# A change to a kernel

A Trainium2 kernel in raw Bass for eight cores. Each change is traced through the code before it is run; then its result is given, and at the end why.

## The inputs

From the reference program:

~~~python
kernel_name = 'mk_decoder_preln_d2_seqx_r8_15be74'
~~~

The reference program's inputs, by name, type and shape, before any split over the cores:

~~~text
x: float32 [4, 256, 256]
ctx_1024: float32 [4, 256, 128]
L0_attn_w_q: float32 [256, 256]
L0_attn_w_k: float32 [256, 256]
L0_attn_w_v: float32 [256, 256]
L0_attn_w_o: float32 [256, 256]
L0_xattn_in_proj_w: float32 [256, 128]
L0_xattn_conv_w: float32 [256, 1, 4]
L0_xattn_conv_b: float32 [256]
L0_xattn_x_proj_w: float32 [40, 256]
L0_xattn_dt_proj_w: float32 [256, 8]
L0_xattn_dt_proj_b: float32 [256]
L0_xattn_A_log: float32 [256, 16]
L0_xattn_D: float32 [256]
L0_ffn_c_fc: float32 [256, 1024]
L0_ffn_c_proj: float32 [256, 1024]
L1_attn_key: float32 [2, 256, 256]
L1_attn_value: float32 [2, 256, 256]
L1_attn_Wqkv: float32 [768, 256]
L1_attn_Wproj: float32 [256, 256]
L1_attn_bproj: float32 [256]
L1_xattn_Wq: float32 [256, 2048]
L1_xattn_Wk: float32 [128, 2048]
L1_xattn_Wv: float32 [128, 2048]
L1_xattn_Wo: float32 [2048, 256]
L1_xattn_gq: float32 [128]
L1_xattn_gk: float32 [128]
L1_ffn_wg: float32 [32, 256]
L1_ffn_w1: float32 [32, 256, 96]
L1_ffn_v1: float32 [32, 256, 96]
L1_ffn_w2: float32 [32, 96, 256]
~~~

## The kernel

This version passes the check below. Parts that the changes do not touch are left out, as marked.

~~~python
from contextlib import ExitStack
import concourse.bass as bass
from concourse import mybir
F32 = mybir.dt.float32
BF16 = mybir.dt.bfloat16
I32 = mybir.dt.int32
F32R = mybir.dt.float32r
ALU = mybir.AluOpType
ACT = mybir.ActivationFunctionType
AX = mybir.AxisListType
P = 128
B, S, D = 4, 256, 256
T = B * S // P
KD = D // P
TOK = B * S
CD = 128
H, HD = 16, 16
NS, DR, TAPS = 16, 8, 4
CSEG = S + TAPS - 1
F = 1024
KF = F // P
NCORES = 8
OH = H // B
OW = OH * HD
WAC = 3 * OW
XH, XD = 16, 128
XW = XH * XD
E, EF, TOPK = 32, 96, 8
GE = 4
NG = E // GE
GW = GE * EF
GT = GW // P
EPS = 1e-5
SBANKS = (0, 1)
DECAY_BANKS = (3, 6)
PAIRS = P // (2 * HD)
WO_BANKS = (4, 5, 0, 1)
GATED_BANKS = (0, 1, 4, 5)
CONTEXT_BANKS = ((6, 7), (2, 3))
# ... lines 40 to 45 stand in the diff
ROOT_FACTOR = ROOT_PART ** 5 * 3 / 8
NEG = -1e30
CPC = TAPS + 3 + NS
CREDIT = 4
class Own:
    def __init__(self, eng, sem):
        self.eng, self.sem, self.n = eng, sem, 0
    def __call__(self, ins):
        ins.then_inc(self.sem, 1)
        self.n += 1
        self.eng.wait_ge(self.sem, self.n)
def decoder(nc, a, out, b_scratch):
    with ExitStack() as ctx:
        def sb(name, shape, dt=F32):
# ... lines 60 to 62 left out
        bank = [ctx.enter_context(nc.psum_tensor(f"bank{i}", [P, 512], F32)) for i in range(8)]
# ... lines 64 to 76 left out
        mv = sb("mv", [P, T, 2])
        nv = sb("nv", [P, T])
        ny = sb("ny", [P, T])
        nt = sb("nt", [P, T])
# ... lines 81 to 83 left out
        QK = sb("QK", [P, 2, KD, TOK])
        QT, KT = QK[:, 0], QK[:, 1]
        ATTN = sb("ATTN", [P, 4224])
        V = ATTN[:, 0:2176].rearrange("p (t h d) -> p t h d", t=T, h=H)
# ... lines 88 to 91 left out
        rden = sb("rden", [P, 2, H])
# ... lines 93 to 102 left out
        CTXP = sb("CTXP", [P, B * CSEG])
        CTX = CTXP.rearrange("p (b l) -> p b l", b=B)
        CF = sb("CF", [P, KD, F])
        CPT = sb("CPT", [P, KF, D], BF16)
# ... lines 107 to 125 left out
        QS = CPT[:].rearrange("p k n -> p (k n)").bitcast(F32)[:, 0:B * P].rearrange("p (b q) -> p b q", b=B)
        ATO = sb("ATO", [P, B * OH, HD])
# ... lines 128 to 130 left out
        rdo = sb("rdo", [P, B * OH])
        VV = ATTN[:, 0:2 * XW].rearrange("p (t n) -> p t n", t=2)
        WKV = QK[:].rearrange("p a k n -> p (a k n)").rearrange("p (w n) -> p w n", w=2)
        KTC = QK[:].rearrange("p a k n -> p (a k n)").rearrange("p (h s) -> p h s", h=XH)
# ... lines 135 to 137 left out
        QO = X[:].rearrange("p t e -> p (t e)").rearrange("p (h b q) -> p h b q", h=OH, b=B)
# ... lines 139 to 156 left out
        CP = shared("CP", [P, KF, D])
# ... lines 158 to 163 left out
        inw = shared("inw", [P, KD, CD])
# ... lines 165 to 179 left out
        CFR = shared("CFR", [P, KD, F], F32R)
# ... lines 181 to 193 left out
        W2 = [w.rearrange("p (i e) -> p i e", e=D) for w in (W2A[:], CF[:].rearrange("p k n -> p (k n)"), KRAW[1])]
        together = (("inw", "pch_xpw"), ("own", "dtw"), ("wa", "wp", "bp", "gqk_wg"), ("we5", "we6"), ("w2_1", "w2_2"))
        group = {n: g for g in together for n in g}
        first = {n: group.get(n, (n,))[0] for n in a}
        whole = {n: 16 * len(group.get(n, (n,))) for n in a}
        load_sems = {n: sem(f"load_{n}") for n in a if first[n] == n}
        load = {n: load_sems[first[n]] for n in a}
# ... lines 201 to 204 left out
        def ev(name):
            if name not in names:
                names[name] = sem(name)
            return names[name]
# ... lines 209 to 213 left out
        def _(sp):
            def get(name, dst):
                sp.dma_start(dst, a[name]).then_inc(load[name], 16)
            get("inw", inw[:])
            get("pch_xpw", pch_xpw[:])
            get("x", X[:])
            get("ctxT", CTX[:, :, TAPS - 1:])
            get("w0", W0.rearrange("p k n -> p (k n)").rearrange("p (j k o) -> p j k o", j=4, k=KD))
            get("own", own_[:])
            get("dtw", dtw[3 * 2 * NS:, :])
            get("cf", CF[:])
            get("cp", CP[:])
            get("wa", WA[:])
            get("wp", WP[:])
            get("bp", bp[:])
            get("gqk_wg", gqk_wg[:])
            sp.wait_ge(ev("xd"), 2)
            sp.dma_start(b_scratch, XR[0:NS, :]).then_inc(ev("b_saved"), 16)
            sp.wait_ge(ev("b_saved"), 16)
            for n in range(NS):
                if n == 1:
                    sp.wait_ge(ev("dt_sum"), KD)
                if n >= len(BROWS):
# ... lines 237 to 244 stand in the diff
            get("wo", WO)
            sp.wait_ge(ev("pj_mm"), T)
            get("we4", WE[4])
            sp.wait_ge(ev("xn_t"), 8)
            get("we5", WE[5])
            get("we6", WE[6])
            sp.wait_ge(ev("kv_mm3"), 2)
            sp.wait_ge(ev("q_mm3"), 2)
            for g in range(4):
                get("we%d" % g, WE[g])
            get("w2_0", W2[0])
            sp.wait_ge(ev("s_mm3"), 8)
            get("we7", WE[7])
            sp.wait_ge(ev("kt_mm"), XH // 2)
            get("w2_1", W2[1])
            get("w2_2", W2[2])
            for name in load:
                sp.wait_ge(load[name], whole[name])
            sp.wait_ge(ev("x_final"), 1)
            sp.dma_start(out, XO[:]).then_inc(ev("stored"), 16)
            sp.wait_ge(ev("stored"), 16)
        @block.gpsimd
        def _(pool):
            own = Own(pool, own_p)
            pool.sem_inc(ev("y_acc"), CREDIT)
# ... lines 270 to 286 left out
            pool.wait_ge(load["inw"], whole["inw"])
            pool.wait_ge(load["pch_xpw"], whole["pch_xpw"])
# ... lines 289 to 294 left out
            def root(n, y, v):
                pool.wait_ge(ev("var"), n)
                pool.tensor_tensor(y, v, mhalf[:, 0:v.shape[-1]], ALU.pow).then_inc(ev("root"), 1)
            own(pool.memset(BC[:], 0.0))
            own(pool.tensor_tensor(comb[:], identf[:, 0:2 * NS], identf[:, 2 * NS:4 * NS], ALU.add))
            own(pool.tensor_tensor(comb[:], comb[:], identf[:, 4 * NS:6 * NS], ALU.add))
# ... lines 301 to 304 left out
            for j in range(4):
                pool.tensor_scalar(T2f[:, j * KD * D:(j + 1) * KD * D], W0f[:, j * KD * D:(j + 1) * KD * D],
                                   sw[:, j:j + 1], MAGIC, ALU.mult, ALU.add).then_inc(ev("w0_scaled"), 1)
# ... lines 308 to 313 left out
            for j in range(4):
                pool.tensor_scalar(W0T[:, j].rearrange("p k o -> p (k o)"), T2f[:, j * KD * D:(j + 1) * KD * D], -MAGIC,
                                   1.0, ALU.add, ALU.mult).then_inc(ev("w0t"), 1)
            pool.wait_ge(load["own"], whole["own"])
            for c in range(2):
                cs = slice(c * 512, c * 512 + 512)
# ... lines 320 to 328 left out
            def scan_inputs(m):
                n, half = m // 2, slice(m % 2 * 512, m % 2 * 512 + 512)
                pool.wait_ge(ev("b_row%d" % (n % len(BROWS))), 16 * (n // len(BROWS) + 1))
                if m >= 2:
                    pool.wait_ge(ev("scan"), CREDIT + 2 * (m - 2) + KD)
                pool.tensor_tensor(DBU[m % 2], DTU[:, :, half],
                                   BROWS[n % len(BROWS)][:, half].unsqueeze(1).broadcast_to([P, KD, 512]), ALU.mult
                                   ).then_inc(ev("dbu"), 1)
            def sum_states(m):
                pool.wait_ge(ev("cm"), CREDIT + m + 1)
                pool.wait_ge(ev("y_acc"), CREDIT + m)
                ys = Y[:, :, m % 2 * 512:m % 2 * 512 + 512]
                pool.tensor_tensor(ys, ys, PROD[:, m % 2].rearrange("p (k b) l -> p k (b l)", k=KD), ALU.add
                                   ).then_inc(ev("y_acc"), 1)
            pool.wait_ge(ev("dt_sum"), KD)
            half = slice(TOK // 2, TOK)
            pool.tensor_tensor(DTU[:, 0, half], DT[:, 0, half], U[:, 0, half], ALU.mult).then_inc(ev("dt_ready"), 1)
# ... lines 346 to 354 left out
            lo, hi = slice(0, T // 2), slice(T // 2, T)
            root(1, ny[:, lo], nv[:, lo])
            root(2, ny[:, hi], nv[:, hi])
            root(3, ny[:, lo], nv[:, lo])
            root(4, ny[:, hi], nv[:, hi])
            for i in range(T):
# ... lines 361 to 364 left out
                pool.tensor_scalar(QZ[:, i % 2, :], SQ[:, i % 2, :], -MAGIC, 1.0, ALU.add, ALU.mult
                                   ).then_inc(ev("qz"), 1)
                pool.wait_ge(ev("norm_root"), 1)
                t, q = i // 4, i % 4
                keys = KRAW[t][:, q * 512:q * 512 + 512].rearrange("p (h d) -> p h d", h=4)
                norms = rk[:, t * XH + 4 * q:t * XH + 4 * q + 4].unsqueeze(2).broadcast_to([P, 4, XD])
                pool.tensor_tensor(keys, keys, norms, ALU.mult).then_inc(ev("kn"), 1)
                if i == 5:
                    pool.wait_ge(ev("w_hi"), 1)
                    pool.tensor_tensor(WA2[1][:], WA[:], WA2[0][:].bitcast(F32), ALU.subtract).then_inc(ev("w_lo"), 1)
            root(5, ny[:, lo], nv[:, lo])
            root(6, ny[:, hi], nv[:, hi])
            root(7, ny[:, 0:1], nv[:, 0:1])
            root(8, ny[:, 0:1], nv[:, 0:1])
        @block.scalar
# ... lines 380 to 385 stand in the diff
            act.wait_ge(load["w0"], whole["w0"])
            for j in range(4):
                act.activation(U.rearrange("p k n -> p (k n)")[:, j * KD * D:(j + 1) * KD * D],
                               W0f[:, j * KD * D:(j + 1) * KD * D],
                               ACT.Abs, accum_out=absW[:, j:j + 1]).then_inc(ev("abs_w"), 1)
            act.wait_ge(ev("abs_w"), 4)
            act.wait_ge(load["cf"], whole["cf"])
            act.activation(U.rearrange("p k n -> p (k n)"), CF[:].rearrange("p k n -> p (k n)"), ACT.Abs,
                           accum_out=absW[:, 4:5]).then_inc(ev("abs_w"), 1)
            act.wait_ge(ev("abs_w"), 5)
            act.wait_ge(load["cp"], whole["cp"])
            act.activation(U.rearrange("p k n -> p (k n)"), CP[:].rearrange("p k n -> p (k n)"), ACT.Abs,
                           accum_out=absW[:, 5:6]).then_inc(ev("abs_w"), 1)
            act.wait_ge(ev("abs_w"), 6)
            for c in range(2):
                for k in range(KD):
                    act.wait_ge(ev("conv_mm"), 2 * c + k + 1)
                    act.activation(U[:, k, c * 512:c * 512 + 512], bank[4 + 2 * c + k][:], ACT.Silu,
# ... lines 404 to 410 left out
                for k in range(KD):
                    act.wait_ge(ev("dt_mm"), 2 * c + k + 1)
                    act.activation(T1[:, k, c * 512:c * 512 + 512], bank[5 + 2 * c - k][:], ACT.Abs,
                                   bias=pch[:, k, TAPS + 2:TAPS + 3]).then_inc(ev("dt_abs"), 1)
            act.wait_ge(ev("xq"), T)
            x_rows(0)
            act.wait_ge(ev("xq_t"), 1)
            act.activation(XQT[:, 0, :], bank[0][:].bitcast(BF16), ACT.Copy).then_inc(ev("xqt"), 1)
            x_rows(1)
            magnitudes(0)
            for c in range(2):
                act.wait_ge(ev("sbc_mm"), c + 1)
                act.activation(SBC[:, c * 512:c * 512 + 512], bank[2 + c][:], ACT.Copy).then_inc(ev("sbc"), 1)
# ... lines 424 to 429 stand in the diff
                act.wait_ge(ev("qk_mm0"), 4 + i + 1)
# ... lines 431 to 438 stand in the diff
                    t = 2 * i + j
                    ins = act.activation(V[:, t, :, 0:HD], bank[2 + i][:, j * D:(j + 1) * D].rearrange(
                        "p (h d) -> p h d", h=H), ACT.Copy, scale=co[:, t:t + 1])
                ins.then_inc(ev("v_out0"), 1)
            def exponentials(b, u):
                g, nk = H * b + u, 1 + u % 2
                act.wait_ge(ev("mx0"), g + 1)
                act.wait_ge(ev("t_mm0"), CREDIT + g - 1)
                sbank = bank[SBANKS[u % len(SBANKS)]]
                for j in range(2):
                    ins = act.activation(PR[:, u % 2, j, 0:nk * P], sbank[:, j * S:j * S + nk * P], ACT.Exp,
                                         bias=mx[:, u % 4, j:j + 1])
                ins.then_inc(ev("exp0"), 1)
            def probs_out(b, u):
                g, nk = H * b + u, 1 + u % 2
                act.wait_ge(ev("t_mm0"), CREDIT + g + 1)
                act.wait_ge(ev("o_mm0"), CREDIT + g - 1)
                act.activation(PT[:, u % 2, :, 0:nk, :], bank[2][:].rearrange(
                    "p (j k q) -> p j k q", j=2, k=2)[:, :, 0:nk, :], ACT.Copy).then_inc(ev("pt0"), 1)
            def decay(m):
                half = slice(m % 2 * 512, m % 2 * 512 + 512)
                for k in range(KD):
                    act.wait_ge(ev("scan"), CREDIT + 2 * m + k - 1)
                    act.activation(DECAY[k][:].rearrange("p (b l) -> p b l", b=2)[:, :, 1:],
                                   DT[:, k, half].rearrange("p (b l) -> p b l", b=2)[:, :, 1:],
                                   ACT.Exp, scale=A2[:, k, m // 2:m // 2 + 1]).then_inc(ev("da"), 1)
# ... lines 465 to 471 left out
            def key_rows(n):
                b, hp = n // (H // 2), n % (H // 2)
                if n % (H // 2 * 2) == 0:
                    act.wait_ge(ev("k_out"), 2 + b)
                if n >= PAIRS:
                    act.wait_ge(ev("s_mm0"), CREDIT + 2 * (n - PAIRS) + 2)
                act.activation(KM[:, hp % PAIRS, :], KT[:, hp // PAIRS, b * S:(b + 1) * S], ACT.Copy,
                               scale=own_[:, 8 + hp % PAIRS:9 + hp % PAIRS]).then_inc(ev("km"), 1)
            key_rows(0)
            key_rows(1)
            act.wait_ge(ev("a_neg"), 1)
            act.wait_ge(ev("dt_ready"), 2)
            decay(0)
            for g in range(H * B):
                exponentials(g // H, g % H)
                if g >= 1:
                    probs_out((g - 1) // H, (g - 1) % H)
                if g % 2 == 0 and g // 2 + 2 < H // 2 * B:
                    key_rows(g // 2 + 2)
                if g % 2 == 0 and g:
# ... lines 492 to 498 stand in the diff
                               ).then_inc(ev("ck_out"), 1)
                act.wait_ge(ev("ck_out"), u + 1)
                for j in range(4):
                    h = 4 * q + j
                    ins = act.activation(sqj[:, j % 2, j // 2 * XD:(j // 2 + 1) * XD], KRAW[t][:, h * XD:(h + 1) * XD],
# ... lines 504 to 521 stand in the diff
                act.wait_ge(ev("ln1"), half + 1)
# ... lines 523 to 532 stand in the diff
                    act.wait_ge(ev("xn_t"), 4 * (L - 2) + n + 1)
                    act.activation(XN2[0][:, n % 2, n // 2 * 512:n // 2 * 512 + 512], bank[XN_BANKS[L][n]][:], ACT.Copy
                                   ).then_inc(ev("xn_hi"), 1)
            act.wait_ge(ev("gated"), B)
            for u in range(4, 7):
                context(u)
            high(2, 0)
            context(7)
            for i in range(T + 2):
                if i == 3:
                    act.wait_ge(load["wa"], whole["wa"])
                    act.activation(WA2[0][:], WA[:], ACT.Copy).then_inc(ev("w_hi"), 1)
                if i < T:
                    act.wait_ge(ev("fc_mm"), i + 1)
                    if i >= 2:
                        act.wait_ge(ev("qz"), i - 1)
                    for c in range(2):
                        ins = act.activation(RL[:, i % 2, c * 512:c * 512 + 512], bank[2 * (i % 2) + c][:], ACT.Relu,
                                             scale=swi[:, 4:5])
                    ins.then_inc(ev("relu"), 1)
                    act.wait_ge(ev("relu"), i + 1)
                    act.activation(SQ[:, i % 2, :], RL[:, i % 2, :], ACT.Square).then_inc(ev("square"), 1)
                    if i == 0:
                        high(2, 1)
                if i >= 2:
                    t = i - 2
                    act.wait_ge(ev("qz_t"), t + 1)
                    if t >= 2:
# ... lines 561 to 566 stand in the diff
                act.activation(KTC[:, 2 * p:2 * p + 2, :].rearrange("p h s -> p (h s)"), bank[KT_BANKS[p]][:], ACT.Copy,
                               scale=g2[:]).then_inc(ev("kt_out"), 1)
            high(3, 0)
            for p in range(XH // 4):
                cross_keys_out(p)
            high(3, 1)
            for c in range(2):
                act.wait_ge(ev("kv_mm3"), c + 1)
                act.activation(KV3[:, c * 512:c * 512 + 512], bank[4 + c][:], ACT.Copy).then_inc(ev("kv_out3"), 1)
            def own_exp(u):
                act.wait_ge(ev("mx3"), u + 1)
                if u >= 2:
                    act.wait_ge(ev("t_mm3"), u - 1)
                for j in range(2):
                    ins = act.activation(PR[:, u % 2, j, :], bank[1 + u % 3][:, j * S:(j + 1) * S], ACT.Exp,
# ... lines 582 to 604 left out
            def cross_exp(p):
# ... lines 606 to 608 left out
                for j in range(2):
                    h = 2 * p + j
                    ins = act.activation(PR[:, p % 2, j, :], bank[(2, 3, 0)[p % 3]][:, j * S:(j + 1) * S], ACT.Exp,
# ... lines 612 to 617 left out
                act.activation(PT[:, p % 2], bank[4 + p % 2][:].rearrange("p (j k q) -> p j k q", j=2, k=2), ACT.Copy
                               ).then_inc(ev("cross_pt"), 1)
            def cross_heads_out(p):
                act.wait_ge(ev("cross_o_mm"), p + 1)
                if p >= 2:
                    act.wait_ge(ev("cross_y_mm"), p - 1)
                act.activation(OT[:, p % 2].rearrange("p j q -> p (j q)"), bank[6 + p % 2][:, 0:2 * P], ACT.Copy
                               ).then_inc(ev("cross_ot"), 1)
            for p in range(XH // 2 + 2):
                if p < XH // 2:
                    cross_exp(p)
                if 1 <= p <= XH // 2:
                    cross_probs_out(p - 1)
                if p >= 2:
# ... lines 632 to 637 stand in the diff
                    act.wait_ge(ev("moe_h"), g - 1)
                act.activation(SG[:, g % 2, :], bank[2 + 2 * (g % 2)][:, 0:GW], ACT.Silu).then_inc(ev("moe_sg"), 1)
            def hidden_out(g):
                act.wait_ge(ev("moe_t_mm"), g + 1)
                if g >= 2:
                    act.wait_ge(ev("moe_y_mm"), g - 1)
                act.activation(HT3[:, g % 2, :], bank[6 + g % 2][:, 0:GW], ACT.Copy).then_inc(ev("moe_ht"), 1)
            for g in range(NG + 1):
                if g < NG:
                    silu(g)
                if g >= 1:
                    hidden_out(g - 1)
        @block.vector
        def _(dve):
            own = Own(dve, own_v)
            def inverse_root(src, mul, add, out_scale, v, y, t, i):
                c = (ROOT_FACTOR * out_scale) ** -2
                own(dve.tensor_scalar(v, src, mul * c, add * c, ALU.mult, ALU.add))
                own(dve.tensor_scalar(i, v.bitcast(I32), 1, None, ALU.arith_shift_right))
                own(dve.tensor_scalar(y.bitcast(I32), i, -1.0, float(ROOT_BITS), ALU.mult, ALU.add))
                own(dve.tensor_tensor(t, y, y, ALU.mult))
                own(dve.scalar_tensor_tensor(t, t, -1.0, v, ALU.mult, ALU.mult))
                own(dve.scalar_tensor_tensor(y, t, ROOT_STEP1, y, ALU.add, ALU.mult))
                own(dve.tensor_tensor(t, y, y, ALU.mult))
                own(dve.scalar_tensor_tensor(t, t, -1.0, v, ALU.mult, ALU.mult))
                own(dve.scalar_tensor_tensor(t, t, ROOT_STEP2[0], t, ALU.add, ALU.mult))
                return dve.scalar_tensor_tensor(y, t, ROOT_STEP2[1], y, ALU.add, ALU.mult)
            def sums(tiles):
                for t in tiles:
                    ins = dve.bn_stats(stats[:, t, :], X[:, t, :])
                own(ins)
                for t in tiles:
                    ins = dve.bn_aggr(mv[:, t, :], stats[:, t, :])
                own(ins)
            def variance(n, v, src):
                dve.tensor_scalar(v, src, EPS, None, ALU.add).then_inc(ev("var"), 1)
                dve.wait_ge(ev("root"), n)
            def deviations(n, tiles):
                ts = slice(tiles[0], tiles[-1] + 1)
                variance(n, nv[:, ts], mv[:, ts, 1])
            def normalise(event, tiles):
                for t in tiles:
                    dve.tensor_scalar(XN[:, t, :], X[:, t, :], mv[:, t, 0:1], ny[:, t:t + 1], ALU.subtract, ALU.mult
                                      ).then_inc(ev(event), 1)
            halves = (range(T // 2), range(T // 2, T))
            def quantise(src):
                own(dve.tensor_reduce(am[:], src[:], AX.X, ALU.max, apply_absolute_value=True))
                own(dve.tensor_scalar(am[:], am[:], EPS, None, ALU.max))
# ... lines 686 to 688 left out
                for t in range(T):
                    ins = dve.tensor_scalar(src[:, t, :], src[:, t, :], sx[:, t:t + 1], MAGIC, ALU.mult, ALU.add)
# ... lines 691 to 697 left out
            for name in ("cm", "scan", "on0"):
                dve.sem_inc(ev(name), CREDIT)
            dve.wait_ge(load["x"], whole["x"])
            sums(range(T))
            own(inverse_root(mv[:, :, 1], 1.0, EPS, 1.0, nv[:], ny[:], nt[:], ni[:]))
            normalise("ln0", range(T))
            dve.wait_ge(ev("mean_mm"), 1)
            own(dve.tensor_scalar(swi[:, 0:4], bank[2][:, 0:4], 1.0 / (D * D), EPS, ALU.mult, ALU.max))
# ... lines 706 to 708 left out
            dve.wait_ge(load["own"], whole["own"])
# ... lines 710 to 714 left out
            def queries(i):
                dve.wait_ge(ev("qk_mm0"), i + 1)
                cs = slice(i // 2 * 512, i // 2 * 512 + 512)
                dve.scalar_tensor_tensor(QT[:, i % 2, cs], bank[i][:], cq[:, 0:1], SBC[:, cs], ALU.mult, ALU.mult
                                         ).then_inc(ev("q_raw"), 1)
            def b_and_c(c):
                cs = slice(c * 512, c * 512 + 512)
                dve.wait_ge(ev("xd"), c + 1)
                own(dve.tensor_copy(BCH[:, cs], XR[0:3 * 2 * NS, cs]))
                own(dve.scalar_tensor_tensor(BCF[:, cs], BCH[:, cs], cpart[:, 0:1], XR[0:3 * 2 * NS, cs],
                                             ALU.mult, ALU.add))
                own(dve.tensor_copy(BCH[:, cs], BCF[:, cs]))
                dve.scalar_tensor_tensor(BC[0:3 * 2 * NS, cs], BCH[:, cs], cpart[:, 1:2], BCF[:, cs], ALU.mult, ALU.add
                                         ).then_inc(ev("bc"), 1)
            def relu(c):
                for k in range(KD):
                    dve.wait_ge(ev("dt_abs"), 2 * c + k + 1)
                    dve.tensor_scalar(DT[:, k, c * 512:c * 512 + 512], bank[5 + 2 * c - k][:],
                                      pch[:, k, TAPS + 2:TAPS + 3], 0.0, ALU.add, ALU.max).then_inc(ev("dt_relu"), 1)
# ... lines 734 to 742 left out
            dve.tensor_scalar(T1, T2, 1.0, 1.0, ALU.add, ALU.subtract).then_inc(ev("dt_round"), 1)
# ... lines 744 to 750 left out
            for k in range(KD):
                ins = dve.tensor_tensor(DT[:, k], DT[:, k], T1[:, k], ALU.add)
            own(ins)
            for k in range(KD):
                dve.wait_ge(ev("dt_ln"), k + 1)
                dve.tensor_tensor(DT[:, k], DT[:, k], T3[:, k], ALU.add).then_inc(ev("dt_sum"), 1)
            dve.wait_ge(ev("dt_sum"), KD)
            half = slice(0, TOK // 2)
            dve.tensor_tensor(DTU[:, 0, half], DT[:, 0, half], U[:, 0, half], ALU.mult)
            dve.tensor_tensor(DTU[:, 1], DT[:, 1], U[:, 1], ALU.mult).then_inc(ev("dt_ready"), 1)
            def maxima(b, u):
                nk = 1 + u % 2
                sbank = bank[SBANKS[u % len(SBANKS)]]
                dve.wait_ge(ev("s_mm0"), CREDIT + H * b + u + 1)
                dve.tensor_reduce(mx[:, u % 4, :], sbank[:].rearrange("p (j k) -> p j k", j=2)[:, :, 0:nk * P],
                                  AX.X, ALU.max, negate=True).then_inc(ev("mx0"), 1)
            def scan(m):
                dve.wait_ge(ev("dbu"), m + 1)
                dve.wait_ge(ev("cm"), CREDIT + m)
                for k in range(KD):
                    dve.wait_ge(ev("da"), 2 * m + k + 1)
                    dve.tensor_tensor_scan(ST[:, k], DECAY[k][:], DBU[m % 2][:, k], 0.0, ALU.mult, ALU.add
                                           ).then_inc(ev("scan"), 1)
            def read_out(m):
                dve.wait_ge(ev("c_mm"), m + 1)
                dve.wait_ge(ev("scan"), CREDIT + 2 * m + KD)
                dve.wait_ge(ev("y_acc"), CREDIT + m - 1)
# ... lines 778 to 780 left out
            def attention_out(b, qt):
                dve.wait_ge(ev("o_mm0"), CREDIT + H * b + H - 1 + qt)
                if b == 0:
                    dve.wait_ge(ev("b_saved"), 16)
                o = bank[4 + qt][:, 0:H * (HD + 1)].rearrange("p (h d) -> p h d", h=H)
                own(dve.reciprocal(rden[:, qt], o[:, :, HD]))
                dve.tensor_tensor(ATT[:, 2 * b + qt, :].rearrange("p (h d) -> p h d", h=H), o[:, :, 0:HD],
                                  rden[:, qt].unsqueeze(2).broadcast_to([P, H, HD]), ALU.mult
                                  ).then_inc(ev("on0"), 1)
            def ahead(g):
                if g < H * B:
                    maxima(g // H, g % H)
            ahead(0)
            ahead(1)
            for m in range(2 * NS):
                ahead(2 * m + 2)
                scan(m)
                if m and 2 * m % H == 0:
                    attention_out(2 * m // H - 1, 0)
                ahead(2 * m + 3)
                read_out(m)
                if m and 2 * m % H == 0:
                    attention_out(2 * m // H - 1, 1)
            dve.wait_ge(ev("mean_mm"), 2)
            own(dve.tensor_scalar(swi[:, 4:6], bank[6][:, 4:6], 1.0 / (D * F), EPS, ALU.mult, ALU.max))
            dve.reciprocal(sw[:, 4:6], swi[:, 4:6]).then_inc(ev("scales"), 1)
            attention_out(B - 1, 0)
            attention_out(B - 1, 1)
            dve.wait_ge(ev("on0"), CREDIT + 2 * B)
# ... lines 810 to 815 stand in the diff
                    for j in range(2):
                        t = 2 * i + j
# ... lines 818 to 828 stand in the diff
            for b in range(B):
                dve.wait_ge(ev("sz"), 2 * b + 2)
                dve.tensor_tensor(gt[:, b], Y[:, :, b * S:(b + 1) * S], zs[:, b], ALU.mult
                                  ).then_inc(ev("gated"), 1)
            def add_gated(batches):
                for b in batches:
                    dve.wait_ge(ev("gated_t"), b + 1)
                    ins = dve.tensor_tensor(X[:, 2 * b:2 * b + 2, :], X[:, 2 * b:2 * b + 2, :],
                                            bank[GATED_BANKS[b]][:].rearrange("p (t e) -> p t e", t=2), ALU.add)
                own(ins)
            def low(L, half):
                for n in (2 * half, 2 * half + 1):
                    part = (slice(None), n % 2, slice(n // 2 * 512, n // 2 * 512 + 512))
                    dve.wait_ge(ev("xn_hi"), 4 * (L - 2) + n + 1)
                    dve.tensor_tensor(XN2[1][part], bank[XN_BANKS[L][n]][:], XN2[0][part].bitcast(F32), ALU.subtract
# ... lines 844 to 852 stand in the diff
            normalise("ln", halves[1])
            def root(src, out_scale, n, dst):
                inverse_root(src, 1.0 / XD, EPS, out_scale, src, dst, nwt[:, 0:n], nwi[:, 0:n]
                             ).then_inc(ev("norm_root"), 1)
            dve.wait_ge(load["gqk_wg"], whole["gqk_wg"])
            dve.tensor_tensor(g2[:], gqk[:, 0:1], gqk[:, 1:2], ALU.mult).then_inc(ev("g2"), 1)
            dve.wait_ge(ev("ssk"), 8)
            root(ssk[:], 1.0, 2 * XH, rk[:])
            for i in range(T + 3):
                if i < T:
                    dve.wait_ge(ev("relu"), i + 1)
                    own(dve.tensor_reduce(rm[:, i:i + 1], RL[:, i % 2, :], AX.X, ALU.max))
                    own(dve.tensor_scalar(rm[:, i:i + 1], rm[:, i:i + 1], rm[:, i:i + 1], EPS, ALU.mult, ALU.max))
# ... lines 866 to 868 left out
                    dve.tensor_scalar(SQ[:, i % 2, :], SQ[:, i % 2, :], rx[:, i:i + 1], MAGIC, ALU.mult, ALU.add
# ... lines 870 to 872 left out
                if i >= 3:
                    t = i - 3
                    if i == T:
                        dve.wait_ge(ev("ffn_out"), T // 2)
                        sums(halves[0])
                    elif i == T + 1:
                        deviations(5, halves[0])
                    elif i == T + 2:
                        normalise("ln", halves[0])
                    dve.wait_ge(ev("qz"), t + 1)
                    dve.wait_ge(ev("pj_mm"), t + 1)
                    dve.scalar_tensor_tensor(X[:, t, :], bank[6 + t % 2][:, 0:D], co2[:, t:t + 1], X[:, t, :],
                                             ALU.mult, ALU.add).then_inc(ev("ffn_out"), 1)
            dve.wait_ge(ev("ffn_out"), T)
            sums(halves[1])
            low(3, 0)
            deviations(6, halves[1])
            normalise("ln", halves[1])
            dve.wait_ge(load["own"], whole["own"])
            own(dve.tensor_scalar(XO[:], X[:, 0, :], own_[:, 0:1], None, ALU.mult))
            dve.scalar_tensor_tensor(XO[:], X[:, 1, :], own_[:, 1:2], XO[:], ALU.mult, ALU.add).then_inc(ev("own_x"), 1)
            dve.wait_ge(ev("own_x"), 1)
            low(3, 1)
            def own_queries(c):
                dve.wait_ge(ev("q_mm3"), c + 1)
                q = bank[6 + c][:].rearrange("p (b h n) -> p b h n", b=2, h=2)
                dst = QS[:, 2 * c:2 * c + 2, :]
                own(dve.tensor_scalar(dst, q[:, :, 0, :], own_[:, 0:1], None, ALU.mult))
                own(dve.scalar_tensor_tensor(dst, q[:, :, 1, :], own_[:, 1:2], dst, ALU.mult, ALU.add))
                for h in range(OH):
                    dve.tensor_scalar(QO[:, h, 2 * c:2 * c + 2], dst, own_[:, 2 + h:3 + h], None, ALU.mult
# ... lines 904 to 917 left out
            o = bank[4][:, 0:B * OH * (HD + 1)].rearrange("p (h d) -> p h d", h=B * OH)
            own(dve.reciprocal(rdo[:], o[:, :, HD]))
            dve.tensor_tensor(ATO[:], o[:, :, 0:HD], rdo[:].unsqueeze(2).broadcast_to([P, B * OH, HD]), ALU.mult
# ... lines 921 to 924 left out
            own(dve.tensor_tensor(XO[:], XO[:], bank[1][:, 0:D], ALU.add))
            def own_layernorm(xt_bank, n):
                own(dve.bn_stats(stats[:, 0, :], XO[:]))
                own(dve.bn_aggr(mv[:, 0, :], stats[:, 0, :]))
                variance(6 + n, nv[:, 0:1], mv[:, 0, 1:2])
                dve.tensor_scalar(XNO[:], XO[:], mv[:, 0, 0:1], ny[:, 0:1], ALU.subtract, ALU.mult
# ... lines 931 to 934 left out
            def query_norms(c):
                heads = slice(c * XH // 2, (c + 1) * XH // 2)
                dve.wait_ge(ev("sq_mm"), 2 * c + 2)
                own(dve.tensor_copy(ssq[:, heads], bank[c][:, heads]))
                root(ssq[:, heads], float(XD) ** -0.5, XH // 2, rs[:, heads])
# ... lines 940 to 962 left out
            own(dve.tensor_tensor(XO[:], XO[:], bank[1][:, 0:D], ALU.add))
# ... lines 964 to 966 left out
            dve.tensor_scalar(GL[:], bank[1][:, 0:E], gm[:, 0:1], None, ALU.add).then_inc(ev("gate_sub"), 1)
            dve.wait_ge(ev("gate_exp"), 1)
            own(dve.tensor_reduce(gm[:, 0:1], GS[:], AX.X, ALU.add))
# ... lines 970 to 974 left out
            own(dve.tensor_reduce(gm[:, 1:2], GS[:], AX.X, ALU.add))
# ... lines 976 to 986 left out
            dve.tensor_tensor(XO[:], XO[:], bank[0][:, 0:D], ALU.add).then_inc(ev("x_final"), 1)
        @block.tensor
        def _(pe):
# ... lines 990 to 995 left out
            for name in ("s_mm0", "t_mm0", "o_mm0"):
                pe.sem_inc(ev(name), CREDIT)
            pe.wait_ge(consts, 1)
            def keep_clock(n, b):
                for _ in range(n):
                    mm(bank[b][:], identb[:], identb[:].unsqueeze(1).broadcast_to([P, 4, P]))
            for k in range(KD):
                keep_clock((8, 1)[k], 3)
# ... lines 1004 to 1007 left out
            keep_clock(3, 3)
            pe.wait_ge(load["ctxT"], whole["ctxT"])
# ... lines 1010 to 1052 left out
            pe.wait_ge(load["dtw"], whole["dtw"])
# ... lines 1054 to 1078 left out
            def scores(b, u):
# ... lines 1080 to 1082 left out
                pe.wait_ge(ev("km"), H // 2 * b + hp + 1)
                if b % 2 == 0 and u == 0:
                    pe.wait_ge(ev("q_out0"), 2 + b)
                pe.wait_ge(ev("exp0"), CREDIT + H * b + u - len(SBANKS) + 1)
# ... lines 1087 to 1091 left out
                ins.then_inc(ev("s_mm0"), 1)
            def transposes(b, u):
                nk = 1 + u % 2
                pe.wait_ge(ev("exp0"), CREDIT + H * b + u + 1)
                pe.wait_ge(ev("pt0"), CREDIT + H * b + u)
# ... lines 1097 to 1101 left out
            def values(b, u):
                hp, qt = u // 2, u % 2
                nk = 1 + qt
                pe.wait_ge(ev("pt0"), CREDIT + H * b + u + 1)
                if hp == 0:
                    pe.wait_ge(ev("on0"), CREDIT + 2 * b - 1 + qt)
# ... lines 1108 to 1112 left out
                ins.then_inc(ev("o_mm0"), 1)
            def c_rows(m):
                pe.wait_ge(ev("cm"), CREDIT + m)
# ... lines 1116 to 1120 left out
            keep_clock(12, 0)
            scores(0, 0)
            scores(0, 1)
            pe.wait_ge(ev("v_out0"), 4)
            keep_clock(12, 2)
            for g in range(H * B):
                if g + 2 < H * B:
                    scores((g + 2) // H, (g + 2) % H)
                transposes(g // H, g % H)
                if g >= 1:
                    values((g - 1) // H, (g - 1) % H)
                if g % 2 == 0 and g:
                    c_rows(g // 2)
            pe.wait_ge(ev("abs_w"), 6)
            pe.wait_ge(ev("scan"), CREDIT + 2 * KD * NS)
# ... lines 1136 to 1157 stand in the diff
                    t = 2 * i + j
                    for k in range(KD):
# ... lines 1160 to 1166 stand in the diff
                pe.wait_ge(ev("gated"), b + 1)
                for l in range(2):
                    for k in range(KD):
                        ins = pe.transpose(bank[GATED_BANKS[b]][:, l * D + k * P:l * D + (k + 1) * P],
                                           gt[:, b, k, l * P:(l + 1) * P], identf[:])
                ins.then_inc(ev("gated_t"), 1)
            def transpose_xn(L, half):
                for k in range(KD):
                    n = 2 * half + k
                    for t in range(4):
                        if k == 0:
                            pe.wait_ge(ev("ln"), T * (L - 2) + 4 * half + t + 1)
                        ins = pe.transpose(bank[XN_BANKS[L][n]][:, t * P:(t + 1) * P],
                                           XN[:, 4 * half + t, k * P:(k + 1) * P], identf[:])
# ... lines 1181 to 1184 left out
            for u in range(4, 7):
                context(u)
            transpose_xn(2, 0)
            context(7)
            pe.wait_ge(ev("ck_out"), 7)
            keep_clock(8, 6)
            pe.wait_ge(ev("ffn_w"), 2)
            for i in range(T + 3):
                if i < T:
# ... lines 1194 to 1197 left out
                    for c in range(2):
                        for k in range(KD):
                            for j in range(2):
                                ins = mm(bank[2 * (i % 2) + c][:], XN2[j][:, k, i * P:(i + 1) * P],
                                         CFR[:, k, c * 512:c * 512 + 512], k + j == 0, k + j == KD)
# ... lines 1203 to 1215 left out
                if i >= 3:
# ... lines 1217 to 1222 left out
                    for k in range(KF):
                        ins = mm(bank[6 + t % 2][:, 0:D], HT[:, t % 2, k, :], CPT[:, k, :], k == 0, k == KF - 1)
# ... lines 1225 to 1242 left out
            for c in range(2):
                split_ready(3, 4 * c)
                for name, first, cols in (("kv_mm3", 4, slice(OW, 3 * OW)), ("q_mm3", 6, slice(0, 2 * OW))):
# ... lines 1246 to 1300 left out
            pe.wait_ge(load["wp"], whole["wp"])
# ... lines 1302 to 1315 left out
            pe.wait_ge(load["wq"], whole["wq"])
# ... lines 1317 to 1379 left out
            pe.wait_ge(load["wo"], whole["wo"])
# ... lines 1381 to 1389 left out
            keep_clock(14, 4)
            own_transpose(2, bank[0])
            pe.wait_ge(load["gqk_wg"], whole["gqk_wg"])
# ... lines 1393 to 1395 left out
            def gate_up(g):
                pe.wait_ge(load["we%d" % g], whole["we%d" % g])
# ... lines 1398 to 1410 left out
            def down(g):
                pe.wait_ge(ev("moe_ht"), g + 1)
                for j in range(GT):
                    i = GT * g + j
                    if i % 8 == 0:
                        pe.wait_ge(load["w2_%d" % (i // 8)], whole["w2_%d" % (i // 8)])
# ... lines 1417 to 1426 left out
                if g >= 1:
                    down(g - 1)
def kernel(**inputs):
    import numpy as np
    import concourse.bacc as bacc
    from concourse.bass_utils import run_bass_kernel_spmd
    v = {k: np.asarray(x) for k, x in inputs.items()}
    def rows(w, tiles):
        return w.reshape(tiles, P, -1).transpose(1, 0, 2)
    w0 = np.stack([rows(v["L0_attn_w_" + j].T, KD) for j in "qkvo"], axis=1)
    chan = np.concatenate([v["L0_xattn_conv_w"][:, 0, :], v["L0_xattn_conv_b"][:, None], v["L0_xattn_D"][:, None],
                           v["L0_xattn_dt_proj_b"][:, None], v["L0_xattn_A_log"]], axis=1)
    xp = v["L0_xattn_x_proj_w"].T
# ... lines 1440 to 1445 stand in the diff
        "pch_xpw": rows(np.concatenate([chan] + 3 * [xp[:, DR:]] + [xp[:, :DR]], axis=1), KD),
        "dtw": v["L0_xattn_dt_proj_w"].T,
        "cf": rows(v["L0_ffn_c_fc"], KD),
        "cp": rows(v["L0_ffn_c_proj"].T, KF),
        "bp": v["L1_attn_bproj"][None, :],
# ... lines 1451 to 1457 stand in the diff
    shared |= {"w2_%d" % i: w2[i] for i in range(3)}
    shared = {n: np.ascontiguousarray(x) for n, x in shared.items()}
    wqkv = v["L1_attn_Wqkv"].reshape(OH, B, 3, HD, D)
    wproj = v["L1_attn_Wproj"].T.reshape(B, OW, D)
    row = np.arange(P)
    pairs = (row[:, None] // (2 * HD) == np.arange(PAIRS)).astype(np.float32)
    cores = []
    for core in range(NCORES):
        batch, half = divmod(core, 2)
        order = [(batch + i) % B for i in range(B)]
        wq, wk, wv = (wqkv[:, batch, j].reshape(OW, D).T for j in range(3))
        own = np.zeros((P, 8), np.float32)
        own[:, half] = 1
# ... lines 1471 to 1474 left out
        cores.append({
            "x": rows(v["x"][order].reshape(TOK, D), T),
            "ctxT": v["ctx_1024"][order].transpose(2, 0, 1),
            "wa": rows(np.concatenate([wq, wk, wv], axis=1), KD),
            "wp": rows(wproj[order].reshape(D, D), KD),
            "own": np.concatenate([own, pairs], axis=1),
        })
    cores = [shared | {n: np.ascontiguousarray(x) for n, x in c.items()} for c in cores]
# ... lines 1483 to 1490 left out
    return np.concatenate([r.results[c]["out_dram"] for c in range(NCORES)]).reshape(B, S, D)
~~~

## The check

Each version is built for the chip and then run in the instruction-level simulator with its race detector on. The run must end, and the outputs must be finite and agree with the reference within bounds. A version can fail by a data race, a semaphore race, a deadlock, NaN or inf, wrong values, a read of memory that it has not written, or a refusal by the build. The simulator fills memory that was never written with NaN and refuses most reads of bytes that still belong to an earlier tile. The race detector takes semaphore waits and drains, with what follows from them, as order. Queue order serves between TensorE's matmuls and transposes, except in the row-tile case below; on another engine it does not order a compute instruction's write after an earlier compute instruction's read, whatever the distance. It also counts as data races, when nothing orders them, two engines on one PSUM bank and 32-partition quadrant, reads included; two matmuls from different row tiles of one tiling mode into one bank and quadrant; and two Pool instructions in which different Q7 cores both read or both write the same 16 partitions, the cores being counted from each operand's start partition. A wait on an engine's compute instruction covers its earlier compute instructions. Most reads of SBUF or PSUM bytes last written under another tensor's name are refused, padding included.

## Change 1, to the kernel above

~~~diff
--- before.py
+++ after.py
@@ -40,6 +40,7 @@
 KT_BANKS = (4, 5, 4, 5, 2, 3, 2, 3)
 XN_BANKS = {2: (0, 1, 6, 7), 3: (0, 1, 2, 3)}
 MAGIC = 1.5 * 2.0 ** 23
+UNITS = ((0, 0), (0, 2), (0, 1), (0, 3), (1, 0), (1, 1), (1, 2), (1, 3))
 ROOT_BITS = 0x5F1FFFF9
 ROOT_STEP1, ROOT_PART = 2.38924456, 0.703952253
 ROOT_STEP2 = (10 / (3 * ROOT_PART ** 2), 5 / ROOT_PART ** 4)
@@ -237,8 +238,10 @@
                     sp.wait_ge(ev("dbu"), 2 * (n - len(BROWS)) + 2)
                 sp.dma_start(BROWS[n % len(BROWS)], b_scratch[n:n + 1, :].broadcast_to([P, TOK])
                              ).then_inc(ev("b_row%d" % (n % len(BROWS))), 16)
-            sp.wait_ge(ev("s_mm0"), CREDIT + 16 * B)
-            get("wkv", WKV)
+            parts = QK[:].rearrange("p a k (b n) -> p (a k) b n", b=B)
+            for name, batches in (("wkv_a", slice(0, B - 1)), ("wkv_b", slice(B - 1, B))):
+                sp.wait_ge(ev("s_mm0"), CREDIT + H * batches.stop)
+                get(name, parts[:, :, batches, :])
             sp.wait_ge(ev("gated_t"), B)
             get("wq", WQ[:])
             sp.wait_ge(ev("qz"), T)
@@ -380,6 +383,7 @@
         def _(act):
             for name in ("exp0", "pt0"):
                 act.sem_inc(ev(name), CREDIT)
+            act.preload_act_table(ACT.Silu)
             for k in range(KD):
                 act.wait_ge(ev("tap_t"), k + 1)
                 act.activation(TAPT[:, k].rearrange("p j n -> p (j n)"), bank[k][:], ACT.Copy).then_inc(ev("tapt"), 1)
@@ -424,6 +428,7 @@
             magnitudes(1)
             act.wait_ge(ev("dt_abs"), 4)
             act.wait_ge(ev("w0t"), 4)
+            act.preload_act_table(ACT.Exp)
             act.activation(T2, T1, ACT.Exp, scale=-1.0).then_inc(ev("dt_exp"), 1)
             act.activation(A2[:], pch[:, :, TAPS + 3:], ACT.Exp).then_inc(ev("a_exp"), 1)
             for i in range(4):
@@ -431,8 +436,10 @@
                 act.activation(KT[:, i % 2, i // 2 * 512:i // 2 * 512 + 512], bank[i][:], ACT.Copy, scale=swi[:, 1:2]
                                ).then_inc(ev("k_raw"), 1)
             act.wait_ge(ev("dt_exp"), 1)
+            act.preload_act_table(ACT.Ln)
             for k in range(KD):
                 act.activation(T3[:, k, :], T2[:, k, :], ACT.Ln, bias=onesf[:, 0:1]).then_inc(ev("dt_ln"), 1)
+            act.preload_act_table(ACT.Exp)
             def values_out(i):
                 act.wait_ge(ev("v_mm0"), i + 1)
                 for j in range(2):
@@ -492,7 +499,7 @@
                     decay(g // 2)
             probs_out(B - 1, H - 1)
             def context(u):
-                t, q = u // 4, u % 4
+                t, q = UNITS[u]
                 act.wait_ge(ev("cv_mm"), u + 1)
                 act.activation(VV[:, t, q * 512:q * 512 + 512], bank[CONTEXT_BANKS[u % 2][1]][:], ACT.Copy)
                 act.activation(KRAW[t][:, q * 512:q * 512 + 512], bank[CONTEXT_BANKS[u % 2][0]][:], ACT.Copy
@@ -504,18 +511,22 @@
                                          ACT.Square, accum_out=ssk[:, t * XH + h:t * XH + h + 1])
                 ins.then_inc(ev("ssk"), 1)
                 act.wait_ge(ev("ssk"), u + 1)
+            act.preload_act_table(ACT.Silu)
+            act.wait_ge(ev("o_mm0"), CREDIT + 16 * B)
+            context(0)
             act.wait_ge(ev("scales"), 2)
             for raw, j in ((CP, 5), (CF, 4)):
                 act.activation(raw[:], raw[:], ACT.Copy, scale=sw[:, j:j + 1], bias=MAGIC).then_inc(ev("ffn_scaled"), 1)
-            act.wait_ge(ev("o_mm0"), CREDIT + 16 * B)
-            context(0)
             act.wait_ge(ev("xq_t"), 3)
             act.activation(XQT[:, 0, :], bank[0][:].bitcast(BF16), ACT.Copy).then_inc(ev("xqt"), 1)
-            for n, (raw, dst) in enumerate(((CP, CPT), (CF, CFR))):
+            context(1)
+            def ternary(n):
+                raw, dst = ((CP, CPT), (CF, CFR))[n]
                 act.wait_ge(ev("ffn_scaled"), n + 1)
                 if n == 1:
                     act.wait_ge(ev("ffn_w"), 1)
                 act.activation(dst[:], raw[:], ACT.Sign, bias=minus_magic[:]).then_inc(ev("ffn_w"), 1)
+            ternary(0)
             def gates(half):
                 if half == 0:
                     act.wait_ge(ev("y_acc"), CREDIT + 32)
@@ -523,10 +534,10 @@
                 for t in range(half * T // 2, (half + 1) * T // 2):
                     act.activation(T2.rearrange("p k n -> p (k n)")[:, t * D:(t + 1) * D], X[:, t, :], ACT.Silu,
                                    scale=ny[:, t:t + 1], bias=nt[:, t:t + 1]).then_inc(ev("sz"), 1)
-            context(1)
             gates(0)
+            ternary(1)
+            gates(1)
             context(2)
-            gates(1)
             context(3)
             def high(L, half):
                 for n in (2 * half, 2 * half + 1):
@@ -561,6 +572,7 @@
                         act.wait_ge(ev("pj_mm"), t - 1)
                     act.activation(HT[:, t % 2].rearrange("p k n -> p (k n)"), bank[4 + t % 2][:].bitcast(BF16),
                                    ACT.Copy).then_inc(ev("ht"), 1)
+            act.preload_act_table(ACT.Exp)
             act.wait_ge(ev("g2"), 1)
             def cross_keys_out(p):
                 act.wait_ge(ev("kt_mm"), p + 1)
@@ -632,6 +644,7 @@
                     cross_heads_out(p - 2)
             act.wait_ge(ev("gate_sub"), 1)
             act.activation(GS[:], GL[:], ACT.Exp).then_inc(ev("gate_exp"), 1)
+            act.preload_act_table(ACT.Silu)
             def silu(g):
                 act.wait_ge(ev("moe_gu_mm"), g + 1)
                 if g >= 2:
@@ -810,6 +823,11 @@
             quantise(ATT)
             own(dve.tensor_scalar(co[:], si[:], swi[:, 3:4], None, ALU.mult))
             xqt_high(4)
+            def shift_rows(half, tiles):
+                ts = slice(tiles[0], tiles[-1] + 1)
+                dve.wait_ge(ev("root"), half + 1)
+                dve.scalar_tensor_tensor(nt[:, ts], mv[:, ts, 0], -1.0, ny[:, ts], ALU.mult, ALU.mult
+                                         ).then_inc(ev("ln1"), 1)
             for tiles in halves:
                 for i in range(tiles[0] // 2, tiles[-1] // 2 + 1):
                     dve.wait_ge(ev("wo_mm"), i + 1)
@@ -818,11 +836,13 @@
                         ins = dve.scalar_tensor_tensor(X[:, t, :], bank[WO_BANKS[i]][:, j * D:(j + 1) * D],
                                                        co[:, t:t + 1], X[:, t, :], ALU.mult, ALU.add)
                 own(ins)
+                if tiles[0]:
+                    shift_rows(0, halves[0])
                 sums(tiles)
-                deviations(1 + tiles[0] // (T // 2), tiles)
                 ts = slice(tiles[0], tiles[-1] + 1)
-                dve.scalar_tensor_tensor(nt[:, ts], mv[:, ts, 0], -1.0, ny[:, ts], ALU.mult, ALU.mult
-                                         ).then_inc(ev("ln1"), 1)
+                dve.tensor_scalar(nv[:, ts], mv[:, ts, 1], EPS, None, ALU.add).then_inc(ev("var"), 1)
+                if tiles[0]:
+                    shift_rows(1, halves[1])
             zs = T2.rearrange("p k n -> p (k n)").rearrange("p (b k l) -> p b k l", b=B, k=KD)
             gt = T1.rearrange("p k n -> p (k n)").rearrange("p (b k l) -> p b k l", b=B, k=KD)
             dve.wait_ge(ev("y_acc"), CREDIT + 32)
@@ -844,9 +864,10 @@
                                       ).then_inc(ev("xn_lo"), 1)
             add_gated(range(B // 2))
             sums(halves[0])
-            deviations(3, halves[0])
+            dve.tensor_scalar(nv[:, 0:T // 2], mv[:, 0:T // 2, 1], EPS, None, ALU.add).then_inc(ev("var"), 1)
+            add_gated(range(B // 2, B))
+            dve.wait_ge(ev("root"), 3)
             normalise("ln", halves[0])
-            add_gated(range(B // 2, B))
             sums(halves[1])
             deviations(4, halves[1])
             low(2, 0)
@@ -1136,22 +1157,25 @@
             mm(bank[6][:, 4:6], onesf[:], absW[:, 4:6]).then_inc(ev("mean_mm"), 1)
             values(B - 1, H - 1)
             def context(u):
-                t, q = u // 4, u % 4
+                t, q = UNITS[u]
                 if u == 0:
+                    pe.wait_ge(load["wkv_a"], whole["wkv_a"])
                     pe.wait_ge(ev("scales"), 2)
                     pe.wait_ge(ev("cm"), CREDIT + 32)
                 elif u > 1:
                     pe.wait_ge(ev("ck_out"), u - 1)
+                if u == 2:
+                    pe.wait_ge(load["wkv_b"], whole["wkv_b"])
                 rows = CTX[:, 0, TAPS - 1 + t * P:TAPS - 1 + (t + 1) * P]
                 for w in range(2):
                     ins = mm(bank[CONTEXT_BANKS[u % 2][w]][:], rows, WKV[:, w, q * 512:q * 512 + 512])
                 ins.then_inc(ev("cv_mm"), 1)
-            pe.wait_ge(load["wkv"], whole["wkv"])
             context(0)
             pe.wait_ge(ev("pt0"), CREDIT + H * B)
-            keep_clock(5, 2)
+            context(1)
+            keep_clock(5, 0)
             transpose_xq(T)
-            keep_clock(4, 2)
+            keep_clock(4, 4)
             pe.wait_ge(ev("xqt"), 4)
             for i in range(4):
                 for j in range(2):
@@ -1160,7 +1184,7 @@
                         ins = mm(bank[WO_BANKS[i]][:, j * D:(j + 1) * D], XQT[:, k, t * P:(t + 1) * P], W0T[:, 3, k, :],
                                  k == 0, k == KD - 1)
                 ins.then_inc(ev("wo_mm"), 1)
-            for u in range(1, 4):
+            for u in range(2, 4):
                 context(u)
             gt = T1.rearrange("p k n -> p (k n)").rearrange("p (b k l) -> p b k l", b=B, k=KD)
             for b in range(B):
@@ -1440,6 +1464,7 @@
     w13 = np.stack([v["L1_ffn_" + j].transpose(1, 0, 2).reshape(KD, P, NG, GW) for j in ("w1", "v1")])
     we = w13.transpose(3, 2, 0, 1, 4)
     w2 = v["L1_ffn_w2"].reshape(3, NG * GT // 3, P, D).transpose(0, 2, 1, 3)
+    wkv = np.stack([v["L1_xattn_Wk"], v["L1_xattn_Wv"]], axis=1).reshape(CD, 2 * KD, B, -1)
     shared = {
         "w0": w0,
         "inw": rows(v["L0_xattn_in_proj_w"], KD),
@@ -1451,7 +1476,8 @@
         "gqk_wg": np.concatenate([v["L1_xattn_gq"][:, None], v["L1_xattn_gk"][:, None],
                                   rows(v["L1_ffn_wg"].T, KD).reshape(P, KD * E)], axis=1),
         "wq": rows(v["L1_xattn_Wq"], KD),
-        "wkv": np.stack([v["L1_xattn_Wk"], v["L1_xattn_Wv"]], axis=1),
+        "wkv_a": wkv[:, :, 0:B - 1],
+        "wkv_b": wkv[:, :, B - 1:],
         "wo": v["L1_xattn_Wo"].reshape(XH, XD, D).transpose(1, 0, 2),
     }
     shared |= {"we%d" % g: we[g] for g in range(NG)}
~~~

### Trace

1. Hunks in order.
- `UNITS` is added: the order of the eight (t, q) context units.
- SP: `wkv` becomes `wkv_a` and `wkv_b`, written into `QK` by batch columns behind `s_mm0` 52 and 68.
- ACT: `preload_act_table` calls are added.
- ACT `context(u)` takes `UNITS[u]`. context(0) moves before the CP/CF scaling, context(1) before `ternary(0)`. `ternary(1)` and gates(1) move before context(2).
- DVE: `shift_rows` defers `nt`; var 3 is incremented before `add_gated(range(B // 2, B))`, and root 3 is awaited after it.
- PE: load waits are split, context(1) moves before the transposes, and `keep_clock` goes from bank 2 to banks 0 and 4.
- Host: `wkv` is reshaped and cut in two.

2. Weight layout. `QK` is [P,2,2,1024], 4096 words. `parts` gives word ak*1024 + b*256 + n. `WKV[:, w, n]` is word w*2048 + n, so ak = 2w + k and column = k*1024 + b*256 + n. The host `reshape(CD, 2 * KD, B, -1)` of [128,2,2048] gives [128,4,4,256], the same split. `wkv_a` is [128,4,3,256] and matches `parts[:, :, 0:3, :]`; `wkv_b` is [128,4,1,256]. Dim 0 alone steps partitions.

3. Does a unit read columns not yet loaded? q=0 is columns 0..511, k=0, batches 0 and 1. q=2 is 1024..1535, k=1, batches 0 and 1. Both lie in `wkv_a`, awaited at u==0. u=2 is (0,1), columns 512..1023, which include batch 3; `if u == 2: pe.wait_ge(load["wkv_b"], ...)` stands before it, and q=3 comes later. Closed. All eight pairs occur once in `UNITS`, so `ssk` and `VV` are filled.

4. Does `wkv_a` overwrite live Q or K? The wait is 4 + 48 = 52, the end of scores for batch 2. Each score waits `km`, so the ACT copies from `KT` for batches 0..2 are finished. `key_rows` waits `k_out` 4 at b=2, and scores(2,0) waits `q_out0` 4, so the writers of the second column half are finished. Batch 3 uses columns 768..1023 of each row, outside the slice. `wkv_b` waits 68, all 64 scores. The score operand lines are left out; `KT[..., b * S:(b + 1) * S]` is printed on the ACT side. The `whole` and `load` entries are built from the names in `a`; `wkv_a` and `wkv_b` are in no group of `together`, so they have one semaphore each.

5. Context(0) on PE. It writes banks 6 and 7. It waits `scales` 2 (the DVE read of bank 6), `cm` 36 and, earlier, `scan` 68. ACT takes context(0) before scaling: is there a cycle? `scales` 2 comes from DVE after `mean_mm` 2, which PE issues before; it does not need `ffn_scaled`. `wkv_a` needs only scores. There is no cycle.

6. Context(1) on PE now follows `pt0` 68. It writes banks 2 and 3. Bank 2 held the probability transposes, last read by `probs_out(B-1, H-1)`, which is the 64th `pt0`: 4 + 64 = 68. Bank 3 is a decay bank, last read by scan; `scan` 68 is awaited. No `ck_out` is needed at u=1, since nothing else occupies the pair.

7. `keep_clock(5, 0)`: bank 0 was read by ACT exponentials and DVE maxima at g=62. `transposes` awaited `exp0` 4+g+1 for every g, and each exponential awaited `mx0`. Ordered. `keep_clock(4, 4)`: DVE attention_out(B-1,0) reads bank 4. PE has run `transpose_xq(T)` first, whose source is ATT as quantised after `dve.wait_ge(ev("on0"), CREDIT + 2 * B)`. Its own waits are left out, but it transposes data that depends on that. Bank 2 is no longer touched by the clock matmuls, so context(1)'s result survives. wo matmul i=0 overwrites bank 4 with the first flag, same engine. Bank 0 for i=2 follows `xqt` 4, which covers the ACT copy.

8. Context(2) on PE: `ck_out` 1 releases banks 6 and 7. The `VV` copy precedes the `ck_out` copy on ACT, and a wait covers earlier instructions. Context(3) waits `ck_out` 2 for banks 2 and 3. context(4) waits 3. On ACT, order 0,1,2,3 equals the `cv_mm` order.

9. ACT wait cycle? context(0), scales, xq_t 3, context(1) (`cv_mm` 2, already issued on PE before the transposes), ternary(0), gates(0) on `ln1` 1 and `y_acc` 36, ternary(1), gates(1) on `ln1` 2. `ln1` 2 needs `wo_mm` 4, which needs `xqt` 4, given before, and Pool roots 1 and 2, which need only `var`. PE's context(2) comes after the wo matmuls and ACT reads it after gates(1). No loop closes.

10. `ternary(1)` is later. Its consumer waits `ffn_w` 2 on PE ahead of the FFN. It still waits `ffn_w` 1 and `ffn_scaled` 2. CF's reload as `w2_1` waits `kt_mm`, long after.

11. DVE deferral. tiles lo: X, own, sums, nv lo, var=1. tiles hi: X, own, shift_rows(0) waits root 1, reads mv lo and ny lo, `ln1`=1; sums(hi); nv hi, var=2; shift_rows(1) waits root 2, `ln1`=2. Pool `root(1)` and `root(2)` need exactly var 1 and 2. mv is own'ed in `sums`. nt lo is written after root 1, before gates(0). All correct.

12. Third root. nv lo is rewritten after root 1 was awaited, so Pool's read is over. Pool then rewrites ny lo on var 3: gates read ny, but all `gated` instructions waited up to `sz` 8 earlier on DVE, and shift_rows' read precedes var 3 by several own waits. `add_gated(hi)` touches X tiles 4..7 while Pool powers nv lo. It waits `gated_t` 3 and 4, which PE issues before context(4). `wait root 3` precedes normalise lo; sums(hi) then writes stats and mv hi only. deviations(4) still gives var 4 and awaits root 4. Closed.

13. VV writes: V occupies ATTN words 0..2175, and `o_mm0` 68 is awaited before context(0). q=2 at t=0 is words 1024..1535, dead V bytes. For `KRAW[0]` and `sqj` the placements are left out. The q=2 quarter of `KRAW[0]` is now written before gates(0)'s `y_acc` wait, where it was formerly written after. Whether those bytes are shared with anything Pool still reads is not printed and stays open.

14. `preload_act_table` names functions ACT uses next. It has no tensor operand. The Trainium skill's activation page says a load is placed wherever an activation needs one, so a preload cannot leave a wrong table. Whether the builder takes this call is not printed.

15. Weighing. No fault appears on printed lines. The riskiest new access is the early `wkv_a` write into `QK`, closed by `sp.wait_ge(ev("s_mm0"), CREDIT + H * batches.stop)` together with the `km` waits. The next is context(1) in bank 2, closed by `pt0` 68. What remains open is the hidden placement of `KRAW[0]`. The forecast is a pass.

Verdict before the run: it passes the check (chance of passing: 83 in 100).

### Result

The version passed the check. It also gave the right result on a Trainium2 chip.

## Why change 1 passed

A near version failed with a data race:

~~~text
PsumBankConflict: PSUM bank conflict (core 0): Activation READ(bank2) and the earlier PE WRITE(bank2) both use PSUM bank 2, partitions 0-31, and nothing orders them: the earlier instruction is PE instruction #821 and engine Activation is only synchronized with PE instructions through #809.
Prior Instruction I-4057 :  PE Matmult out=[dt.float32@bank2_set:[[512, 128], [1, 512]]] in=[dt.bfloat16@identb_set:[[128, 128], [0, 4], [1, 128]], dt.bfloat16@identb_set:[[128, 128], [1, 128]]] start_tensor_calc=True stop_tensor_calc=True tile_size=(128, 128) tile_position=(0, 0) 
[cut]
~~~

From that version to this one:

~~~diff
--- before.py
+++ after.py
@@ -41,5 +41,5 @@
 XN_BANKS = {2: (0, 1, 6, 7), 3: (0, 1, 2, 3)}
 MAGIC = 1.5 * 2.0 ** 23
-UNITS = ((0, 0), (0, 2), (1, 0), (1, 2), (0, 1), (0, 3), (1, 1), (1, 3))
+UNITS = ((0, 0), (0, 2), (0, 1), (0, 3), (1, 0), (1, 1), (1, 2), (1, 3))
 ROOT_BITS = 0x5F1FFFF9
 ROOT_STEP1, ROOT_PART = 2.38924456, 0.703952253
@@ -1165,5 +1165,5 @@
                 elif u > 1:
                     pe.wait_ge(ev("ck_out"), u - 1)
-                if u == 4:
+                if u == 2:
                     pe.wait_ge(load["wkv_b"], whole["wkv_b"])
                 rows = CTX[:, 0, TAPS - 1 + t * P:TAPS - 1 + (t + 1) * P]
@@ -1174,7 +1174,7 @@
             pe.wait_ge(ev("pt0"), CREDIT + H * B)
             context(1)
-            keep_clock(5, 2)
+            keep_clock(5, 0)
             transpose_xq(T)
-            keep_clock(4, 2)
+            keep_clock(4, 4)
             pe.wait_ge(ev("xqt"), 4)
             for i in range(4):
~~~

The easiest place to break is PSUM bank 2 once `context(1)` moves ahead of the transposes. Unit 1 uses `CONTEXT_BANKS[1]`, banks 2 and 3. ACT copies bank 2 out with `act.activation(KRAW[t][:, q * 512:q * 512 + 512], bank[CONTEXT_BANKS[u % 2][0]][:], ...)` after waiting `xq_t` 3 and then `cv_mm` 2. Any TensorE write to bank 2 issued after the transpose that raises `xq_t` to 3 is outside these waits.

In this version the clock matmuls after `context(1)` are `keep_clock(5, 0)` and `keep_clock(4, 4)`, so bank 2 is untouched until `context(3)`, which waits `ck_out` 2.

The near version had `keep_clock(5, 2)` and `keep_clock(4, 2)` there. Its message shows this: an Activation read of bank 2 against a PE `Matmult` whose two inputs are `identb_set`, the clock matmul, instruction #821, with ACT synchronised only through #809. The message as shown cuts off the read's own instruction. Among the printed ACT reads of bank 2, the unit-1 copy is the one whose waits, `xq_t` 3 and `cv_mm` 2, end before the clock matmuls of `keep_clock(4, 2)`, with nothing holding those back.

The deciding rule, in the PSUM page and the message, is that two engines on one bank and quadrant need an order. From the code, those matmuls would also overwrite the product before the copy.

The near version's other differences, the order in `UNITS` and `if u == 4:`, agree with each other: its first four units use only columns in `wkv_a`.

The trace in hindsight. The forecast was right. Step 7 decided it: bank 2 "is no longer touched by the clock matmuls, so context(1)'s result survives". Step 6 supplied the other half, the `pt0` 68 wait before bank 2 is written.

Step 1 is false in one point: `ternary(1)` does not move before context(2), since it already stood there. It moves from before gates(0) to after it, as step 10's "later" has it. Step 15's ranking was off rather than its facts: it put the early `wkv_a` write first and bank 2 next. The near version has the same `wkv_a` write, and the failure shown for it is in bank 2.

Step 7 partly rested on left-out waits in `transpose_xq`. The pass settles, for the checker, its bank 4 order, the `KRAW[0]` placement of step 13 and the acceptance of `preload_act_table` in step 14.

To carry over. When a matmul group is moved ahead of filler matmuls, check that none of the fillers writes a PSUM bank whose result another engine still has to read; a wait on the group's own count does not cover matmuls issued after it.
